# A change to a kernel

A Trainium2 kernel in Tile for eight cores. Each change is traced through the code before it is run; then its result is given, and at the end why.

## The inputs

From the reference program:

~~~python
kernel_name = 'mk_audio_tower_d1_tok_audfeat512_r4_ba0586'
~~~

The reference program's inputs, by name, type and shape, before any split over the cores:

~~~text
x: bfloat16 [16, 8008, 1]
L0_tok_W: bfloat16 [128, 64]
L0_tok_pos_embed: bfloat16 [1, 250, 128]
L0_attn_A: bfloat16 [2, 128, 16]
L0_attn_D_skip: bfloat16 [2, 128]
L0_attn_WB: bfloat16 [2, 128, 16]
L0_attn_bB: bfloat16 [2, 16]
L0_attn_WC: bfloat16 [2, 128, 16]
L0_attn_bC: bfloat16 [2, 16]
L0_attn_Wdt: bfloat16 [2, 128, 128]
L0_attn_bdt: bfloat16 [2, 128]
L0_attn_Wlin: bfloat16 [2, 128, 128]
L0_attn_blin: bfloat16 [2, 128]
L0_attn_Wdec: bfloat16 [128, 128]
L0_attn_bdec: bfloat16 [128]
L0_ffn_Wr: bfloat16 [128, 8]
L0_ffn_br: bfloat16 [8]
L0_ffn_W1: bfloat16 [8, 128, 512]
L0_ffn_b1: bfloat16 [8, 512]
L0_ffn_W2: bfloat16 [8, 512, 128]
L0_ffn_b2: bfloat16 [8, 128]
~~~

## The kernel

This version passes the check below. Parts that the changes do not touch are left out, as marked.

~~~python
from concourse import mybir, bass
from concourse.masks import make_identity
from concourse.mybir import AluOpType as ALU, ActivationFunctionType as ACT
BF = mybir.dt.bfloat16
HF = mybir.dt.float16
F32 = mybir.dt.float32
L = 249
P = 125
LP = 2 * P
D, N, E, FF = 128, 16, 8, 512
NG = 16
# ... lines 12 to 97 stand in the diff
    V, S, G, T = nc.vector, nc.scalar, nc.gpsimd, nc.tensor
    x, pos = ins["x"], ins["L0_tok_pos_embed"]
    def dram(t, offset, ap):
        a = t[tuple(slice(None) for _ in t.shape)]
        return bass.AP(a.tensor, offset, ap)
    with tc.sbuf_pool(name="const", bufs=1) as cp, tc.sbuf_pool(name="work", bufs=1) as wp, \
            tc.psum_pool(name="ps", bufs=1) as pp, tc.tile_pool(name="dr", bufs=1, space=bass.MemoryType.DRAM) as dp:
        def ct(shape, dt, name):
            return cp.tile(shape, dt, name=name)
        bufs_of = {"W": 4, "O": 1, "G": 1, "H": 1, "X": 1}
        def bank(shape, tag, name):
            return pp.tile(shape, F32, name=name, tag=tag, bufs=bufs_of[tag])
        S.preload_act_table_set("natural_log_exp_and_others")
# ... lines 111 to 116 left out
        wlin = ct([D, 2, D], BF, "wlin")
        wb = ct([D, 2, N], BF, "wb")
        wc = ct([D, 2, N], BF, "wc")
        at = ct([D, 2, N], BF, "at")
        wdec = ct([D, D], BF, "wdec")
        vb = ct([2, 128], BF, "vb")
        vr = ct([8, 128], BF, "vr")
        w1 = ct([D, E, FF], BF, "w1")
        w1z = ct([D, E, FF], BF, "w1z")
        w1p = ct([D, E, FF], HF, "w1p")
        w2 = ct([128, E, 4, D], BF, "w2")
        b2r = ct([E, D], BF, "b2r")
        wr = ct([D, E], BF, "wr")
        wrz = ct([D, E], BF, "wrz")
        wrp = ct([D, E], HF, "wrp")
        bdr = ct([1, D], BF, "bdr")
        Q = nc.sync
# ... lines 134 to 138 left out
        Q.dma_start(out=xr[:, 0, :, :], in_=dram(x, 0, [[32, P], [32 * P, 2], [1, 64]]))
        Q.dma_start(out=post[:], in_=pos[0, :, :].rearrange("(q p) d -> p q d", q=2))
        Q.dma_start(out=wtok[:], in_=ins["L0_tok_W"][:, :])
        Q.dma_start(out=vb[:], in_=ins["L0_attn_bdt"][:, :])
        Q.dma_start(out=at[:], in_=ins["L0_attn_A"].rearrange("i k e -> k i e"))
        Q.dma_start(out=wdt[:], in_=ins["L0_attn_Wdt"].rearrange("i k e -> k i e"))
        Q.dma_start(out=xr[:P - 1, 1, :, :], in_=dram(x, XL, [[32, P - 1], [32 * P, 2], [1, 64]]))
        Q.dma_start(out=wb[:], in_=ins["L0_attn_WB"].rearrange("i k e -> k i e"))
        Q.dma_start(out=xr[P - 1:P, 1, 0, :], in_=dram(x, XL + 32 * (P - 1), [[32, 1], [1, 64]]))
        Q.dma_start(out=wc[:], in_=ins["L0_attn_WC"].rearrange("i k e -> k i e"))
        Q.dma_start(out=vr[4:6, :].rearrange("p (j n) -> p j n", n=N), in_=dram(ins["L0_attn_bB"], 0, [[N, 2], [0, 8], [1, N]]))
        Q.dma_start(out=vr[6:8, :].rearrange("p (j n) -> p j n", n=N), in_=dram(ins["L0_attn_bC"], 0, [[N, 2], [0, 8], [1, N]]))
        Q.dma_start(out=vr[0:2, :], in_=ins["L0_attn_D_skip"][:, :])
        Q.dma_start(out=vr[2:4, :], in_=ins["L0_attn_blin"][:, :])
        def load_up(e):
            W = ins["L0_ffn_W1"]
            Q.dma_start(out=w1[1:, e:e + 2, :], in_=dram(W, e * D * FF + FF, [[FF, D - 1], [D * FF, 2], [1, FF]]))
            Q.dma_start(out=w1z[1:, e:e + 2, :], in_=dram(W, e * D * FF, [[0, D - 1], [D * FF, 2], [1, FF]]))
        Q.dma_start(out=w1[0:1, :, :], in_=dram(ins["L0_ffn_b1"], 0, [[E * FF, 1], [1, E * FF]]))
        load_up(0)
        load_up(2)
        s0 = ct([128, 128, N], BF, "s0")
# ... lines 161 to 165 left out
        G.affine_select(out=z[:, 120:128], in_=z[:, 120:128], compare_op=ALU.is_ge, fill=0.0, base=0,
                        pattern=[[-16, 8]], channel_multiplier=1)
        G.affine_select(out=z[:, 120:128], in_=z[:, 120:128], compare_op=ALU.is_ge, fill=0.0, base=15,
                        pattern=[[16, 8]], channel_multiplier=-1)
        NA, NL = 4, 6
        a_t = [ct([128, 4, L], F32, f"a{k}") for k in range(NA)]
# ... lines 172 to 175 left out
        rb = [[ct([128, LP], HF, f"rb{i}{b}") for b in range(2)] for i in range(2)]
        xn2 = [ct([P, 2, D], HF, f"xn2{b}") for b in range(2)]
        for i in range(2):
            G.memset(xn2[i][:, :, 0:1], 1.0)
            for b in range(2):
                G.memset(rb[i][b][:, L:], 0.0)
        sela = ct([128, 2, 128, N], BF, "sela")
# ... lines 183 to 185 left out
        bdt = ct([128, 2], F32, "bdt")
        nbdt = ct([128, 2], F32, "nbdt")
        dgd = ct([128, 2, 128], BF, "dgd")
        wf = ct([D, D], HF, "wf")
        brow = ct([1, D], HF, "brow")
        blb = ct([128, 1], BF, "blb")
        wlt = ct([D, D], BF, "wlt")
        wt = ct([64, D], BF, "wt")
        xt = ct([64, 2, 2, P], BF, "xt")
        EN = mybir.EngineType
        uscr = [[dp.tile([8, NG, L], HF, name=f"uscr{i}{b}") for b in range(2)] for i in range(2)]
        R = {}
# ... lines 198 to 204 stand in the diff
            return 0.065 + 0.00104 * n
        def vcost(n):
            return 0.07 + 0.00052 * n
        def acost(n, ptr=0):
            return 0.052 + 0.000833 * n + 0.093 * ptr
        def gcost(n):
            return 0.01 + 0.00217 * n
        def either(n):
            return {"S": acost(n), "V": pcost(n)}
        def copy(eng, dst, src):
            S.copy(dst, src) if eng == "S" else (V if eng == "V" else G).tensor_copy(dst, src)
        def psum(key, tag, shape, name):
            R[key] = bank(shape, tag, name)
            return R[key]
        def matmul_px(b):
            px = psum(("px", b), "W", [64, 2, P], "px")
            for q in range(2):
                mm(px[:, q, :], xr[:, b, q, :], ident[:P, :P], q == 0, q == 1)
        def matmul_pw():
            T.matmul(psum("pw", "G", [64, D], "pw")[:], lhsT=wtok[:], rhs=ident[:], start=True, stop=True)
        def tok(h, b, close):
            for q in range(2):
                mm(h[:, q, :], xt[:, b, q, :], wt[:], q == 0, False)
            mm(h.rearrange("p q d -> p (q d)"), ident[:P, :P], post[:].rearrange("p q d -> p (q d)"), False, close)
        xn = [wp.tile([P, 2, D], HF, name=f"xn{b}") for b in range(2)]
        def ln_tasks(tag, h, qs, dst, lo, prio, hkey, bankkey, outkey):
# ... lines 231 to 235 left out
            def f1():
                for k, q in enumerate(qs):
# ... lines 238 to 240 left out
            def f2():
                S.activation(ln[:], mv[:, :, 1], ACT.Ln, bias=epst[:P, 0:1])
            def f3():
                S.activation(rs[:], ln[:], ACT.Exp, scale=-0.5)
            def f4():
                for k, q in enumerate(qs):
                    V.tensor_scalar(dst[:, q, lo:], h()[:, q, lo:], mv[:, k, 0:1], rs[:, k:k + 1], ALU.subtract, ALU.mult)
            add("V", 0.4 * n if n == 1 else 0.61, prio, f1, r=[hkey], w=["mv" + tag], uses=[bankkey])
            add("S", 0.19, prio, f2, r=["mv" + tag], w=["ln" + tag])
            add("S", 0.1, prio, f3, r=["ln" + tag], w=["rs" + tag])
            add("V", 0.32 * n, prio, f4, r=["rs" + tag, hkey], w=[outkey], uses=[bankkey])
        def s0_part(k):
# ... lines 253 to 280 stand in the diff
        load(0.45, 0.1, lambda: Q.dma_start(out=wlin[:], in_=ins["L0_attn_Wlin"].rearrange("i k e -> k i e")), 20.5, "wlin")
        load(0.45, 0.2, lambda: Q.dma_start(out=wdec[:], in_=ins["L0_attn_Wdec"][:, :]), 20.5, "wdec")
        load(0.45, 0.3, lambda: Q.dma_start(out=bdr[:], in_=dram(ins["L0_attn_bdec"], 0, [[D, 1], [1, D]])), 20.5, "bdr")
        load(1.6, -3, lambda: load_up(4), 18.5, ("w1", 4))
        load(1.6, -3, lambda: load_up(6), 18.5, ("w1", 6))
        def f():
            Q.dma_start(out=wr[1:, :], in_=ins["L0_ffn_Wr"][1:, :])
            Q.dma_start(out=wr[0:1, :], in_=dram(ins["L0_ffn_br"], 0, [[E, 1], [1, E]]))
            Q.dma_start(out=wrz[1:, :], in_=dram(ins["L0_ffn_Wr"], 0, [[0, D - 1], [1, E]]))
            Q.dma_start(out=b2r[:], in_=ins["L0_ffn_b2"][:, :])
        load(1.6, 2.6, f, 20.5, "wr")
        for e in range(0, E, 2):
# ... lines 293 to 306 stand in the diff
        for i in range(2):
            add("G", 0.58, (-7, 5)[i], lambda i=i: G.tensor_scalar(dgd[:, i, :], ident[:], cols[:, i:i + 1], None, ALU.mult), r=["cols"], w=[("dgd", i)])
            for g in range(0, 16, 4):
                add("V", 0.34, (-8 if g == 0 else -3) if i == 0 else 3 + g / 4, lambda i=i, g=g: sel(i, g), r=[("s0", g // 8)], w=[("sela", i, g // 4)], after=13.3)
# ... lines 311 to 324 stand in the diff
        add("S", 0.32, 3.1, f, r=["pwf"], w=["wf"], uses=["pwf"])
        add("G", 0.16, 8.5, lambda: G.tensor_tensor(wrp[:], wr[:], wrz[:], ALU.subtract), r=["wrz", "wr"], w=["wrp"])
        for e in range(E):
            add("G", 1.11, -6 if e < 6 else 8.5, lambda e=e: G.tensor_tensor(w1p[:, e, :], w1[:, e, :], w1z[:, e, :], ALU.subtract),
                r=[("w1z", e // 2), ("w1", e // 2 * 2)], w=[("w1p", e)], after=18.3)
        def prologue(i, b, pr):
            y = yb[i][b]
            yk = ("y", i, b)
# ... lines 333 to 359 stand in the diff
                    else:
                        V.tensor_scalar(dst[:], R[kk][:, :L], cols[:, c + i:c + i + 1], None, ALU.add)
                add({"S": 0.35, "V": 0.39}, 0, pr + (0.3, 1)[n], f, r=[kk, "cols"], w=[("bc", n, i, b)], uses=[kk])
            src = uscr[i][b][:]
            ng = 8 if i else 4
            add("Q", 0.05, pr, lambda: Q.dma_start(out=src.rearrange("j g l -> g j l"), in_=t["u"][:]), r=[("u", i, b)], w=[("uscr", i, b)], lag=3.3)
            for s in ((2, 3) if (i, b) == (0, 0) else range(4) if i == 0 else ((0, 1) if b == 0 else (1, 0))):
                key = ("ue", i, b, s)
                tag = f"ue{ng}"
                def f(s=s, key=key, tag=tag):
                    R[key] = (wp.tile([128, ng, L], HF, name=tag, tag=tag, bufs=4)[:] if ng == 8 else
                              wp.tile([128, 8 * P], HF, name=tag, tag=tag, bufs=6)[:, :ng * L].rearrange("p (g l) -> p g l", g=ng))
                    Q.dma_start(out=R[key].rearrange("p g l -> p (g l)"), in_=bass.AP(src.tensor, src.offset + s * ng * L, [[NG * L, 8], [0, N], [1, ng * L]]))
                add("Q", 0.78 * ng / 4, pr, f, r=[("uscr", i, b)], w=[key], alloc=[(tag, key)], lag=2.1)
        def wide(tag, bufs, ng, n):
            return wp.tile([128, 8 * P], HF, name=tag, tag=tag, bufs=bufs)[:, :ng * n].rearrange("p (g c) -> p g c", g=ng)
        def step(s):
            late = s >= 8
            i, b = s // 8, (s // 4) % 2
            g0 = (s % 2) * 8 if late else (s % 4) * 4
            t = R["pro", i, b]
            dt, u, bb, cb, yv = t["dt"], t["u"], t["bb"], t["cb"], yb[i][b][:, 0:L]
            w = 4 if late else 2
            ng = 2 * w
            second = late and s % 4 >= 2
            lo = P if second else 0
            hi = (L if second else P) if late else L
            n = P if late else L
            c0 = 1 if second else 0
            m0 = n - 1
            a = a_l[s % NL] if late else a_t[s % NA]
            parts = 2 if s in (0, 3, 7) or s > 10 else 1
            byd = s not in (0, 1, 8, 9, 12)
# ... lines 393 to 399 stand in the diff
                def f(k=k, pk=pk):
                    pa = psum(pk, "W", [128, 512], "pa")
                    if 2 <= s < 8:
                        mm(pa[:, :WARMUP], ident[:], s0[:].rearrange("d c n -> d (c n)")[:, :WARMUP], True, True)
# ... lines 404 to 410 stand in the diff
                if not byd:
                    uk = ("pu", s, h)
                    def f(k=k, uk=uk):
                        pu = psum(uk, "W", [128, 512], "pu")
# ... lines 415 to 421 stand in the diff
                        copy(eng, R[src][:, k:k + w, :], R[uk][:, :w * n].rearrange("p (g l) -> p g l", g=w))
                    add(either(w * n), 0, s - 2.15 + 0.1 * h, f, r=[uk] + ([("uep", s, 0)] if h else []), w=[("uep", s, h)], uses=[uk] + ([src] if h else []), alloc=ring if h == 0 else [])
            bp = 2 if s == 0 else 1
            q = ng // bp
            for h in range(bp):
                def f(h=h, q=q):
                    if h == 0:
                        R["bt", s] = wide("bt", 3, ng, n)
                    V.tensor_tensor(R["bt", s][:, h * q:h * q + q, c0:], R[src][:, h * q:h * q + q, lo:hi], bb[:, lo:hi].unsqueeze(1).to_broadcast([128, q, hi - lo]), ALU.mult)
                dep = [src] if byd else [("uep", s, x) for x in ((h,) if bp == 2 else (0, 1))]
                add("V", vcost(q * (hi - lo)), s - 1.05, f, r=dep + [("bc", 0, i, b)], w=[("bt", s, h)], uses=[src] + ([("btr", s)] if h else []), alloc=[("bt", ("btr", s))] if h == 0 else [])
# ... lines 433 to 439 stand in the diff
                    if h == 0:
                        R["ht", s] = wide("ht", 4, ng, n)
                    z0, z1 = h * q, h * q + q
                    V.tensor_tensor_scan(R["ht", s][:, z0:z1].rearrange("p g c -> p (g c)"), a[:, z0:z1].rearrange("p g l -> p (g l)"),
# ... lines 444 to 462 stand in the diff
                        mm(R["po", i, b][:, :L], dgd[:, i, :], yv, True, False)
                    po = R["po", i, b]
                    for c in range(k, k1):
# ... lines 466 to 472 stand in the diff
                add("S", acost(hi - lo), s + 0.3, f, r=[("po", i, b, second)], w=[("rb", i, b, second) if late else ("rb", i, b)], uses=[("po", i, b)])
        def jt(j, shape, name, dt=F32):
            return wp.tile(shape, dt, name=f"{name}_{j[0]}{j[1]}")
        def head_pre(b, pr):
            def f():
# ... lines 478 to 504 stand in the diff
            def f():
# ... lines 506 to 535 stand in the diff
                w1v = w1p[:, e, :].rearrange("d (p c) -> d c p", c=4)
                for x, c in enumerate(range(0, 4, w)):
                    pk = ("ph", nm, e, x)
                    def f(c=c, pk=pk, w1v=w1v):
# ... lines 540 to 546 stand in the diff
                        dst = hh[:].rearrange("f c t -> f (c t)")
                        if eng == "V":
                            V.tensor_scalar(dst, R[pk][:, :4 * P], 0.0, None, ALU.max)
                        else:
                            S.activation(dst, R[pk][:, :4 * P], ACT.Relu)
                    add({"S": 0.468, "V": 0.585}, 0, mp + 0.1 * e, f, r=[pk], w=[hk_], uses=[pk], alloc=[("hh", hk_)])
                pk = ("pe", nm, e)
                def f(e=e, pk=pk):
                    hh = R["hh", j, e]
                    pe = psum(pk, "W", [P, n, D], "pe")
# ... lines 557 to 563 stand in the diff
                    te = wp.tile([P, n, D], HF, name="te", tag="te", bufs=6)
                    R["te", j, e] = te
                    if eng == "V":
                        V.tensor_tensor(te[:], R[pk][:], cw[:, :, e:e + 1].to_broadcast([P, n, D]), ALU.mult)
                    else:
                        S.activation(te[:, 0, :], R[pk][:, 0, :], ACT.Identity, scale=cw[:, 0, e:e + 1])
# ... lines 570 to 576 stand in the diff
                add(either(D), 0, mp + 0.9, lambda eng: copy(eng, mine[:], h2s()), r=hq + [("h2j", nm)], w=[("mine", nm)], uses=[hk])
            acc = jt(j, [P, 2, D], "acc") if last else None
            if last:
                add(either(D), 0, mp + 0.55, lambda eng: copy(eng, acc[:, 0, :], R[hk][:, q0, :]), r=hq + [("h2j", nm)], w=[("acc", nm)], uses=[hk])
            for e, dst in ((E - 2, acc[:, 1, :]), (E - 1, mine[:, 0, :])) if last else ():
                def f(e=e, dst=dst):
                    V.scalar_tensor_tensor(dst, R["pe", nm, e][:, 0, :], cw[:, 0, e:e + 1], acc[:, e - E + 2, :], ALU.mult, ALU.add)
                add("V", 0.27, mp + 0.9, f, r=[("acc", nm), ("pe", nm, e), ("cw", nm)], w=[("acc", nm), ("mine", nm)], uses=[("pe", nm, e)])
            def f():
                with tc.collective(replica_groups=[list(range(8))], shared_outs=[every[:]], sems=1) as cc:
                    (recv,) = cc.sems
                    cc.remote_dma_broadcast_einops(every[:].rearrange("p r q d -> p r (q d)"), mine[:].rearrange("p q d -> p (q d)"), remote_sem=recv, repeat="R p f -> S p R f")
                    cc.wait_inc(recv, 16, acquire=[every[:]])
                ob = out.rearrange("(r b) l d -> b l r d", b=2)[b]
# ... lines 591 to 597 stand in the diff
            step(s)
        prologue(1, 0, 4)
        for s in range(4, 8):
            step(s)
        prologue(1, 1, 8)
        for s in range(8, 10):
            step(s)
        head_pre(0, 9.5)
        job((0, 0, 1), 10.3, 20, False)
        for s in range(10, 12):
            step(s)
        job((0, 1, 1), 12.3, 21, False)
        for s in range(12, 14):
            step(s)
        head_pre(1, 13)
        job((1, 0, 1), 14.3, 22, False)
        for s in range(14, 16):
# ... lines 615 to 618 stand in the diff
~~~

## The check

Each version is built for the chip and then run in the instruction-level simulator with its race detector on. The run must end, and the outputs must be finite and agree with the reference within bounds. A version can fail by a data race, a semaphore race, a deadlock, NaN or inf, wrong values, a read of memory that it has not written, or a refusal by the build. The simulator fills memory that was never written with NaN and refuses most reads of bytes that still belong to an earlier tile. Tile gives a tile its slot at its first write; tiles of one tag take their slots in the order in which the code first writes them, while other ready work may be reordered; a deadlock over slots is found when the kernel is built.

## Change 1, to the kernel above

~~~diff
--- before.py
+++ after.py
@@ -12,86 +12,57 @@
 XL = 8008
 def input_shard_spec():
     return {"x": (("core_a", "core_b", "hbm"), None, None)}
+ORDER = """
+20 26 2 23 0 3V 1 21 24 4 37 5 22 47 11 6 50 7 12S 41 8 13 42 49
+25 9 14 10S 38 67 15 46 73 16 39 52 75 68 17 69 40 70 18 74V 48 76S 71 19S
+59 72V 80 44 77 97 31 81 45 99 82 98V 62 95 100 113 103 96 51 117 34 43 114S 53
+101 105 60 115 33 118S 111 102S 119 137 28 107G 112 78 104 116 125 106 83 65 29 138 135 36
+126 86 84 127 87S 120 35 164 85G 128 109 66 165 90 79 136 27 162 129 32 184 122G 163 172
+130 192 173 121G 182 91 108G 54 55 139 185 92 56 132G 57 140 110 183 93 428 123 131G 94 124
+141 248 194 30 142G 166 133 195 88 134 176 89S 58 193 143G 144 167 174 61 175 145 146 147 186
+168G 148 196 149 155 157 177 150 64 170 156S 158S 151 63 152 153 179V 313 154G 187 219 169G 314 159
+221 220 324 222S 178G 225 325 171 197 226S 239 188G 235 326 227 236S 223 199G 327 198 180 161 240S 181
+190 189G 224 237 241 233 315 228 234 160 200G 316 191 201 238 202 203 242 229G 204 205 206 230G 212
+231 207 214 208 317 243G 209 232 215S 328 213S 318V 210 244G 329S 245 319 418 505 211G 419 246 506 216
+405 247 493 406 330 321G 249 416 494 401 417 250 403 320G 251 495 404S 407 331 252 408S 332G 322 253
+402 323 217 254 496 409 255 333G 507 256S 334 508 410 305 257 295 218 258 275 296S 335 280 259 411
+336 412G 306S 337 338 281S 300 339 290 276S 260 413G 414 420 261 285 291S 270 264 421 286S 262 415 271S
+263 265G 340 497 266S 341 423G 301S 267 342 268S 498S 422 277 343 272 278S 292 344S 282 293S 273V 368 499
+424G 283S 345 269 383 346 369S 388 373 384S 274 279 347 297 500 501G 389S 284 302 425 298S 426 374S 287
+509 348 427 502G 503 349 429 430 363 288S 510V 352 378 303S 511 289 294 299 350 379S 304 504 351 358
+364S 353G 307 512 514G 359S 370 385 308S 354G 513G 375 371S 431 355 386S 360 516G 356S 309 515V 517 376S 518
+357 432 519 310S 520 433 365 311 521 380 434 361S 522 366V 523 390 524 435 362 367 372 377 436S 393
+391V 381V 525 455 394V 526 437 470 438 456S 475 312 439 382 527 387 395 471S 440 476V 450 441 392 528
+396S 460 451V 442 529S 480 461S 443 553 444 481V 543 445G 554S 558 446G 544V 530 397 462 559S 482 398V 531
+532 463S 477 483S 457 533 399 478S 452 458V 534 465 453V 447 548 537 448S 472 466S 549V 485 449 473S 454
+459 464 467 486S 535 400 563 536 468S 568 538G 564V 487 569S 469 474 479 484 560 539S 488V 550 561S 540
+570 551V 541S 545 571V 555 546S 489 573 556V 490S 565 574S 576 491 566V 542 547 552 557 577S 562 567 572
+575 579V 578 580 581 492 582 583
+"""
 class Plan:
     def __init__(self, rings):
-        self.rings, self.tasks, self.writer, self.readers, self.allocs, self.users = rings, [], {}, {}, {t: [] for t in rings}, {}
+        self.rings, self.tasks, self.writer, self.readers = rings, [], {}, {}
     def add(self, eng, cost, prio, fn, r=(), w=(), alloc=(), uses=(), lag=0.0, after=0.0):
-        engs = eng if isinstance(eng, dict) else {eng: cost}
-        t = dict(engs=engs, eng=None, any=isinstance(eng, dict), prio=prio, fn=fn, deps=set(), lag=lag, after=after, n=len(self.tasks), ring=list(alloc))
+        n = len(self.tasks)
+        deps = {self.writer[k] for k in (*r, *w) if k in self.writer}
         for k in r:
-            if k in self.writer:
-                t["deps"].add(self.writer[k])
-            self.readers.setdefault(k, []).append(t["n"])
+            self.readers.setdefault(k, []).append(n)
         for k in w:
-            t["deps"].update(self.readers.pop(k, ()))
-            if k in self.writer:
-                t["deps"].add(self.writer[k])
-            self.writer[k] = t["n"]
-        t["deps"].discard(t["n"])
-        for _, key in alloc:
-            self.users[key] = [t["n"]]
-        for key in uses:
-            self.users[key].append(t["n"])
-        self.tasks.append(t)
-    def run(self):
-        tasks, free, start, end = self.tasks, {}, {}, {}
-        taken = {tag: [] for tag in self.rings}
-        todo = list(range(len(tasks)))
-        def gate(u, eng, raw):
-            o = tasks[u]
-            if o["eng"] == eng:
-                return end[u] + (0.0 if eng == "T" or not raw else 0.12) + o["lag"]
-            return end[u] + 0.2 + o["lag"]
-        def ready(t, eng):
-            at = max(free.get(eng, 0.0), t["after"])
-            for d in t["deps"]:
-                if d not in end:
-                    return None
-                at = max(at, gate(d, eng, True))
-            for tag, key in t["ring"]:
-                k = len(taken[tag]) - self.rings[tag]
-                if k >= 0:
-                    for u in self.users[taken[tag][k]]:
-                        if u not in end:
-                            return None
-                        at = max(at, gate(u, eng, False))
-            return at
-        while todo:
-            cands = {}
-            for n in todo:
-                t = tasks[n]
-                if any(d not in end for d in t["deps"]):
-                    continue
-                for eng, cost in t["engs"].items():
-                    if t["any"] and eng == "V" and self.first in end and self.last not in end:
-                        continue
-                    at = ready(t, eng)
-                    if at is not None:
-                        cands.setdefault(eng, []).append((at, t["prio"], n, cost))
-            assert cands, [tasks[n]["prio"] for n in todo[:20]]
-            best = None
-            for eng, c in cands.items():
-                lo = min(a for a, *_ in c)
-                pick = min((x for x in c if x[0] <= lo + 0.05), key=lambda x: (x[1], x[0], x[2]))
-                for x in sorted(c, key=lambda x: (x[1], x[0], x[2])):
-                    if x[1] >= pick[1] - 0.2:
-                        break
-                    if x[0] < pick[0] + 0.5 * pick[3]:
-                        pick = x
-                        break
-                if best is None or (pick[0], pick[0] + pick[3]) < best[:2]:
-                    best = (pick[0], pick[0] + pick[3], pick[2], eng)
-            at, fin, n, eng = best
-            t = tasks[n]
-            t["eng"], start[n], end[n] = eng, at, fin
-            free[eng] = fin
-            for tag, key in t["ring"]:
-                taken[tag].append(key)
-            todo.remove(n)
-        for n in start:
-            t = tasks[n]
-            t["fn"](t["eng"]) if t["any"] else t["fn"]()
-        return start, end
+            deps.update(self.readers.pop(k, ()))
+            self.writer[k] = n
+        self.tasks.append((fn, deps - {n}, isinstance(eng, dict)))
+    def run(self, order):
+        done = set()
+        for word in order.split():
+            n = int(word.rstrip("VSG"))
+            fn, deps, either = self.tasks[n]
+            assert deps <= done, (n, deps - done)
+            done.add(n)
+            if either:
+                fn(word[-1])
+            elif fn:
+                fn()
+        assert len(done) == len(self.tasks)
 def kernel(tc, ins, outs):
     nc = tc.nc
     out = outs[0]
@@ -198,7 +169,6 @@
         pl_ = Plan({"W": 4, "O": 1, "G": 1, "H": 1, "X": 1, "ue4": 6, "ue8": 4, "bt": 3, "ht": 4, "hc": 4, "te": 6, "hh": 20})
         add = pl_.add
         WARMUP = 384
-        COLD, WARM = 0.000835, 0.000525
         def mm(out_, lhsT, rhs, start, stop):
             T.matmul(out_, lhsT=lhsT, rhs=rhs, start=start, stop=stop, skip_group_check=True)
         def pcost(n):
@@ -253,28 +223,28 @@
             V.tensor_copy(s0[:, 64 * k:64 * k + 64], ident[:, 64 * k:64 * k + 64].unsqueeze(2).to_broadcast([128, 64, N]))
         def sel(i, g):
             V.tensor_tensor(sela[:, i, g * 8:g * 8 + 32], s0[:, g * 8:g * 8 + 32], at[:, i].unsqueeze(1).to_broadcast([128, 32, N]), ALU.mult)
-        add("T", 0.12, -10, matmul_pw, w=["pw"], alloc=[("G", "pw")], after=11.4)
+        add("T", 128, -10, matmul_pw, w=["pw"], alloc=[("G", "pw")], after=11.4)
         add("S", 0.16, -10, lambda: S.copy(wt[:], R["pw"][:]), r=["pw"], w=["wt"], uses=["pw"])
         for b in range(2):
             k = ("px", b)
-            add("T", 0.21, -10 + 3 * b, lambda b=b: matmul_px(b), w=[k], alloc=[("W", k)], after=(11.0, 13.5)[b])
+            add("T", 250, -10 + 3 * b, lambda b=b: matmul_px(b), w=[k], alloc=[("W", k)], after=(11.0, 13.5)[b])
             add(either(LP), 0, -10 + 3 * b, lambda eng, b=b: copy(eng, xt[:, b], R["px", b][:]), r=[k], w=[("xt", b)], uses=[k])
             def h1(b=b):
                 tok(psum(("h1", b), "HX"[b], [P, 2, D], "h1")[:], b, True)
-            add("T", 0.55, -10 + 3 * b, h1, r=[("xt", b), "wt"], w=[("h1", b)], alloc=[("HX"[b], ("h1", b))])
+            add("T", 512, -10 + 3 * b, h1, r=[("xt", b), "wt"], w=[("h1", b)], alloc=[("HX"[b], ("h1", b))])
             ln_tasks(f"t{b}", lambda b=b: R["h1", b], (0, 1), xn[b], 0, -9 + 3 * b, ("h1", b), ("h1", b), ("xn", b))
             def py(b=b):
                 p = psum(("py", b), "W", [128, 512], "py")
                 for q in range(2):
                     mm(p[:, q * P:q * P + P], xn[b][:, q, :], ident[:P, :P], q == 0, q == 1)
-            add("T", 0.42, -9 + 3 * b, py, r=[("xn", b)], w=[("py", b)], alloc=[("W", ("py", b))])
+            add("T", 250, -9 + 3 * b, py, r=[("xn", b)], w=[("py", b)], alloc=[("W", ("py", b))])
             add(either(LP), 0, -9 + 3 * b, lambda eng, b=b: copy(eng, yb[0][b][:], R["py", b][:, :LP]), r=[("py", b)], w=[("y", 0, b)], uses=[("py", b)])
         for k in range(2):
             add("V", 0.6, -8.5, lambda k=k: s0_part(k), w=[("s0", k)], after=10.6)
         for k in range(4):
             def zero(k=k):
                 G.memset(w1z[0:1, 2 * k:2 * k + 2, :].rearrange("p e f -> p (e f)"), 0.0)
-            add("G", 1.0, -8, zero, w=[("w1z", k)], after=11)
+            add("G", 0.89, -8, zero, w=[("w1z", k)], after=11)
         add("G", 0.03, -8, lambda: G.memset(wrz[0:1, :], 0.0), w=["wrz"], after=11)
         def load(cost, prio, fn, after, key):
             add("Q", cost, prio, fn, w=[key], lag=2.2, after=after)
@@ -293,14 +263,14 @@
             load(0.8, 2.7, lambda e=e: Q.dma_start(out=w2[:, e:e + 2, :, :], in_=ins["L0_ffn_W2"][e:e + 2].rearrange("e (p c) d -> p e c d", c=4)), 20.5, ("w2", e))
         def f():
             T.matmul(psum("pvb", "O", [128, 2], "pvb")[:], lhsT=vb[:], rhs=ident[:2, :2], start=True, stop=True)
-        add("T", 0.11, -9.5, f, w=["pvb"], alloc=[("O", "pvb")], after=12.6)
+        add("T", 130, -9.5, f, w=["pvb"], alloc=[("O", "pvb")], after=12.6)
         def f():
             V.tensor_copy(bdt[:], R["pvb"][:])
             V.tensor_scalar(nbdt[:], bdt[:], -1.0, 30.0, ALU.mult, ALU.add)
         add("V", 0.26, -9.2, f, r=["pvb"], w=["bdt"], uses=["pvb"])
         def f():
             T.matmul(psum("pv", "O", [128, 8], "pv")[:], lhsT=vr[:], rhs=ident[:8, :8], start=True, stop=True)
-        add("T", 0.11, -8, f, w=["pv"], alloc=[("O", "pv")], after=16.3)
+        add("T", 8, -8, f, w=["pv"], alloc=[("O", "pv")], after=16.3)
         add("V", 0.08, -8, lambda: V.tensor_copy(cols[:], R["pv"][:]), r=["pv"], w=["cols"], uses=["pv"])
         for k, (wsrc, wdst) in enumerate(((wb, wbrep), (wc, wcrep))):
             add("G", 0.34, -9, lambda a=wsrc, c=wdst: G.tensor_copy(c[:], a[:].unsqueeze(2).to_broadcast([D, 2, 8, N])), w=[("wrep", k)], after=14.0 + 0.6 * k)
@@ -311,14 +281,14 @@
         add("V", 0.07, 3, lambda: V.tensor_copy(blb[:], cols[:, 3:4]), r=["cols"], w=["blb"])
         def f():
             T.matmul(psum("pwl", "G", [D, D], "pwl")[:], lhsT=wlin[:, 1, :], rhs=ident[:], start=True, stop=True)
-        add("T", 0.11, 3, f, r=["wlin"], w=["pwl"], alloc=[("G", "pwl")])
+        add("T", 128, 3, f, r=["wlin"], w=["pwl"], alloc=[("G", "pwl")])
         add("S", 0.16, 3, lambda: S.copy(wlt[:], R["pwl"][:]), r=["pwl"], w=["wlt"], uses=["pwl"])
         def f():
             p = psum("pwf", "H", [D, 2, D], "pwf")
             mm(p[:, 0, :], wlt[:], wdec[:], True, True)
             mm(p[0:1, 1, :], blb[:], wdec[:], False, False)
             mm(p[0:1, 1, :], ones[:, :1], bdr[:], False, True)
-        add("T", 0.33, 3.1, f, r=["wlt", "blb", "wdec", "bdr"], w=["pwf"], alloc=[("H", "pwf")])
+        add("T", 384, 3.1, f, r=["wlt", "blb", "wdec", "bdr"], w=["pwf"], alloc=[("H", "pwf")])
         def f():
             S.copy(wf[:], R["pwf"][:, 0, :])
             S.copy(brow[:], R["pwf"][0:1, 1, :])
@@ -333,27 +303,25 @@
             if i == 1:
                 def f():
                     T.matmul(psum(("pl", b), "G", [128, 512], "pl")[:, :LP], lhsT=wlin[:, 0, :], rhs=rb[0][b][:], start=True, stop=True)
-                add("T", 0.21, pr, f, r=[("rb", 0, b), "wlin"], w=[("pl", b)], alloc=[("G", ("pl", b))])
+                add("T", 250, pr, f, r=[("rb", 0, b), "wlin"], w=[("pl", b)], alloc=[("G", ("pl", b))])
                 add("S", 0.35, pr, lambda: S.activation(y[:], R["pl", b][:, :LP], ACT.Identity, bias=cols[:, 2:3]), r=[("pl", b), "cols"], w=[yk], uses=[("pl", b)])
             yv = y[:, 0:L]
             k = ("pd", i, b)
             def f():
                 T.matmul(psum(k, "G", [128, 512], "pd")[:, :L], lhsT=wdt[:, i, :], rhs=yv, start=True, stop=True)
-            add("T", 0.21, pr, f, r=[yk], w=[k], alloc=[("G", k)])
+            add("T", 249, pr, f, r=[yk], w=[k], alloc=[("G", k)])
             t = {n: wp.tile([128, L], d, name=f"{n}{i}{b}") for n, d in (("rr", F32), ("ee", F32), ("ll", F32), ("dt", HF), ("u", HF), ("bb", HF), ("cb", HF))}
             R["pro", i, b] = t
             add("S", 0.35, pr, lambda: S.activation(t["rr"][:], R[k][:, :L], ACT.Relu, bias=nbdt[:, i:i + 1], scale=-1.0), r=[k, "bdt"], w=[("rr", i, b)], uses=[k])
             add("S", 0.39, pr, lambda: S.activation(t["ee"][:], t["rr"][:], ACT.Exp, bias=c30[:, 0:1], scale=-1.0), r=[("rr", i, b)], w=[("ee", i, b)])
             add("S", 0.3, pr, lambda: S.activation(t["ll"][:], t["ee"][:], ACT.Ln, bias=1.0), r=[("ee", i, b)], w=[("ll", i, b)])
-            def f():
-                V.scalar_tensor_tensor(t["dt"][:], R[k][:, :L], bdt[:, i:i + 1], t["ll"][:], ALU.add, ALU.max)
-                V.tensor_tensor(t["u"][:], t["dt"][:], yv, ALU.mult)
-            add("V", 0.71, pr, f, r=[k, ("ll", i, b), yk, "bdt"], w=[("dt", i, b), ("u", i, b)], uses=[k])
+            add("V", 0.39, pr, lambda: V.scalar_tensor_tensor(t["dt"][:], R[k][:, :L], bdt[:, i:i + 1], t["ll"][:], ALU.add, ALU.max), r=[k, ("ll", i, b), "bdt"], w=[("dt", i, b)], uses=[k])
+            add({"V": 0.2, "G": 0.55}, 0, pr, lambda eng: (V if eng == "V" else G).tensor_tensor(t["u"][:], t["dt"][:], yv, ALU.mult), r=[("dt", i, b), yk], w=[("u", i, b)])
             for n, (wrep, dst, c) in enumerate(((wbrep, t["bb"], 4), (wcrep, t["cb"], 6))):
                 kk = ("pbc", n, i, b)
                 def f(wrep=wrep, kk=kk):
                     T.matmul(psum(kk, "W", [128, 512], "pbc")[:, :L], lhsT=wrep[:, i].rearrange("k j n -> k (j n)"), rhs=yv, start=True, stop=True)
-                add("T", 0.21, pr + (0.3, 1)[n], f, r=[yk, ("wrep", n)], w=[kk], alloc=[("W", kk)])
+                add("T", 249, pr + (0.3, 1)[n], f, r=[yk, ("wrep", n)], w=[kk], alloc=[("W", kk)])
                 def f(eng, dst=dst, c=c, kk=kk):
                     if eng == "S":
                         S.activation(dst[:], R[kk][:, :L], ACT.Identity, bias=cols[:, c + i:c + i + 1])
@@ -393,7 +361,6 @@
             src = ("ue", i, b, s % 2 if late else s % 4) if byd else ("ue", "pe", s)
             ring = [] if byd else [("ue4", src)]
             ab = ("al", s % NL) if late else ("at", s % NA)
-            pec = COLD if s < 2 else WARM
             for h in range(2):
                 k = h * w
                 pk = ("pa", s, h)
@@ -404,7 +371,7 @@
                     for m in range(w):
                         g = g0 + k + m
                         mm(pa[:, m * m0:m * m0 + m0], sela[:, i, g * 8:g * 8 + 8, :].rearrange("d j n -> d (j n)"), dt[:, lo + 1 - c0:hi], m == 0, m == w - 1)
-                add("T", (w * m0 + (WARMUP if 2 <= s < 8 else 0)) * pec, s - 2.2 + 0.1 * h, f, r=[("dt", i, b)] + [("sela", i, (g0 + k) // 4)], w=[pk], alloc=[("W", pk)])
+                add("T", w * m0 + (WARMUP if 2 <= s < 8 else 0), s - 2.2 + 0.1 * h, f, r=[("dt", i, b)] + [("sela", i, (g0 + k) // 4)], w=[pk], alloc=[("W", pk)])
                 def f(k=k, pk=pk):
                     S.activation(a[:, k:k + w, 1:], R[pk][:, :w * m0].rearrange("p (g l) -> p g l", g=w), ACT.Exp)
                 add("S", acost(w * m0), s - 2.2 + 0.1 * h, f, r=[pk], w=[("a", s, h), ab + (h,)], uses=[pk])
@@ -415,7 +382,7 @@
                         for m in range(w):
                             g = g0 + k + m
                             mm(pu[:, m * n:m * n + n], s0[:, g * 8:g * 8 + 8, :].rearrange("d j n -> d (j n)"), u[:, :n], m == 0, m == w - 1)
-                    add("T", w * n * pec, s - 2.15 + 0.1 * h, f, r=[("u", i, b)] + [("s0", x) for x in range((g0 + k) // 8, (g0 + k + w - 1) // 8 + 1)], w=[uk], alloc=[("W", uk)])
+                    add("T", w * n, s - 2.15 + 0.1 * h, f, r=[("u", i, b)] + [("s0", x) for x in range((g0 + k) // 8, (g0 + k + w - 1) // 8 + 1)], w=[uk], alloc=[("W", uk)])
                     def f(eng, k=k, uk=uk, h=h):
                         if h == 0:
                             R[src] = wp.tile([128, 8 * P], HF, name="ue4", tag="ue4", bufs=6)[:, :ng * n].rearrange("p (g l) -> p g l", g=ng)
@@ -433,7 +400,7 @@
             if second:
                 def f(eng):
                     copy(eng, R["bt", s][:, :, 0], R["ht", s - 2][:, :, P - 1])
-                add({"G": 0.08, "S": 0.12}, 0, s - 0.55, f, r=[("bt", s, 0)] + [("ht", s - 2, x) for x in range(2 if s > 12 else 1)], w=[("bt", s, 0)], uses=[("btr", s), ("htr", s - 2)])
+                add({"G": 0.14, "S": 0.1, "V": 0.075}, 0, s - 0.55, f, r=[("bt", s, 0)] + [("ht", s - 2, x) for x in range(2 if s > 12 else 1)], w=[("bt", s, 0)], uses=[("btr", s), ("htr", s - 2)])
             q = ng // parts
             for h in range(parts):
                 def f(h=h):
@@ -444,19 +411,16 @@
                                          R["bt", s][:, z0:z1].rearrange("p g c -> p (g c)"), 0.0, ALU.mult, ALU.add)
                 add("V", 0.049 + 0.002083 * q * n, s, f, r=([("a", s, h)] if parts == 2 else [("a", s, 0), ("a", s, 1)]) + [("bt", s, h if bp == 2 else 0), ("ord", s - 1)] + [ab + (x,) for x in range(2)], w=[("ht", s, h), ("ord", s)],
                     uses=[("btr", s)] + ([("htr", s)] if h else []), alloc=[("ht", ("htr", s))] if h == 0 else [])
-                if s == 0 and h == 0:
-                    pl_.first = len(pl_.tasks) - 1
-                pl_.last = len(pl_.tasks) - 1
-            cuts = [("G", 0, 3), ("V", 3, 8)] if s == 15 else [("G", 0, w), ("V" if s in (3, 7) else "G", w, ng)]
-            for x, (eng, k, k1) in enumerate(cuts):
-                def f(eng=eng, k=k, k1=k1, x=x):
+            cuts = [(k, k + 2) for k in range(0, 8, 2)] if s == 15 else [(0, w), (w, ng)]
+            for x, (k, k1) in enumerate(cuts):
+                def f(eng, k=k, k1=k1):
                     if ("hc", s) not in R:
                         R["hc", s] = wide("hc", 4, ng, n)
                     {"G": G, "V": V}[eng].tensor_tensor(R["hc", s][:, k:k1, c0:], R["ht", s][:, k:k1, c0:], cb[:, lo:hi].unsqueeze(1).to_broadcast([128, k1 - k, hi - lo]), ALU.mult)
                 m = (k1 - k) * (hi - lo)
-                dep = [("ht", s, k * parts // ng)] + ([("ht", s, 1)] if k1 > ng // 2 and parts == 2 else [])
-                add(eng, gcost(m) if eng == "G" else vcost(m), s, f, r=dep + [("bc", 1, i, b)] + ([("hc", s, 0)] if x else []) * 0, w=[("hc", s, x)], uses=[("htr", s)] + ([("hcr", s)] if x else []), alloc=[("hc", ("hcr", s))] if x == 0 else [])
-            for x, (eng, k, k1) in enumerate(cuts):
+                dep = [("ht", s, k * parts // ng)]
+                add({"G": gcost(m), "V": vcost(m)}, 0, s, f, r=dep + [("bc", 1, i, b)] + ([("hc", s, 0)] if x else []) * 0, w=[("hc", s, x)], uses=[("htr", s)] + ([("hcr", s)] if x else []), alloc=[("hc", ("hcr", s))] if x == 0 else [])
+            for x, (k, k1) in enumerate(cuts):
                 def f(k=k, k1=k1, x=x):
                     if s % 4 == 0 and x == 0:
                         psum(("po", i, b), "O", [128, 512], "po")
@@ -466,7 +430,7 @@
                         g = g0 + c
                         mm(po[:, lo:hi], z[:, 120 - 8 * g:248 - 8 * g], R["hc", s][:, c, c0:], False, g == NG - 1)
                 fi = s % 4 == 0 and x == 0
-                add("T", ((k1 - k) * (hi - lo) + (L if fi else 0)) * pec, s + 0.3, f, r=[("hc", s, x), ("dgd", i)], w=[("po", i, b, second)], uses=[("hcr", s)] + ([] if fi else [("po", i, b)]), alloc=[("O", ("po", i, b))] if fi else [])
+                add("T", (k1 - k) * (hi - lo) + (L if fi else 0), s + 0.3, f, r=[("hc", s, x), ("dgd", i)], w=[("po", i, b, second)], uses=[("hcr", s)] + ([] if fi else [("po", i, b)]), alloc=[("O", ("po", i, b))] if fi else [])
             if s in (3, 7) or late and s % 2:
                 def f():
                     S.activation(rb[i][b][:, lo:hi], R["po", i, b][:, lo:hi], ACT.Relu)
@@ -478,27 +442,26 @@
                 h2 = psum(("h2", b), "HX"[b], [P, 2, D], "h2")
                 tok(h2[:], b, False)
                 mm(h2[:], ones[:, :P], brow[:].unsqueeze(1).to_broadcast([1, 2, D]), False, False)
-            add("T", 0.65, pr, f, r=[("xt", b), "wt", "wf"], w=[("h2", b, 0), ("h2", b, 1)], alloc=[("HX"[b], ("h2", b))])
+            add("T", 768, pr, f, r=[("xt", b), "wt", "wf"], w=[("h2", b, 0), ("h2", b, 1)], alloc=[("HX"[b], ("h2", b))])
         def job(j, hp, mp, last):
             b, q0, n = j
             qs = range(q0, q0 + n)
             hk = ("h2", b)
             hq = [("h2", b, q) for q in qs]
             nm = f"{b}{q0}"
-            jc = WARM
             def h2s():
                 return R[hk][:, q0:q0 + n, :]
             def f():
                 for q in qs:
                     mm(R[hk][:, q, :], rb[1][b][:, q * P:q * P + P], wf[:], False, True)
-            add("T", 0.1 * n, hp, f, r=["wf", ("rb", 1, b, bool(q0))], w=hq, uses=[hk])
+            add("T", 128 * n, hp, f, r=["wf", ("rb", 1, b, bool(q0))], w=hq, uses=[hk])
             add("T", 0, hp, lambda: None, r=hq, w=[("h2j", nm)])
             ln_tasks("m" + nm, lambda: R[hk], list(qs), xn2[b], 1, hp, ("h2j", nm), hk, ("xn2", nm))
             def f():
                 pq = psum(("pq", nm), "G", [128, 512], "pq")
                 for k, q in enumerate(qs):
                     mm(pq[:, k * P:k * P + P], xn2[b][:, q, :], ident[:P, :P], k == 0, k == n - 1)
-            add("T", 0.1 * n, hp, f, r=[("xn2", nm)], w=[("pq", nm)], alloc=[("G", ("pq", nm))])
+            add("T", 125 * n, hp, f, r=[("xn2", nm)], w=[("pq", nm)], alloc=[("G", ("pq", nm))])
             xm = jt(j, [128, n * P], "xm", HF)
             add(either(n * P), 0, hp, lambda eng: copy(eng, xm[:], R["pq", nm][:, :n * P]), r=[("pq", nm)], w=[("xm", nm)], uses=[("pq", nm)])
             rp = hp + 0.3
@@ -506,30 +469,30 @@
                 pr = psum(("pr", nm), "G", [P, n, E], "pr")
                 for k in range(n):
                     mm(pr[:, k, :], xm[:, k * P:k * P + P], wrp[:], k == 0, k == n - 1)
-            add("T", 0.1, rp, f, r=[("xm", nm), "wrp"], w=[("pr", nm)], alloc=[("G", ("pr", nm))])
+            add("T", 8, rp, f, r=[("xm", nm), "wrp"], w=[("pr", nm)], alloc=[("G", ("pr", nm))])
             lg, mx, ex, nm0 = jt(j, [P, E], "lg"), jt(j, [P, 8], "mx"), jt(j, [P, E], "ex"), jt(j, [P, 1], "nm0")
             sm, cw = jt(j, [P, 1], "sm"), jt(j, [P, 1, E], "cw")
             cwh = jt(j, [P, 1, E], "cwh", HF)
             add("S", 0.06, rp, lambda: S.copy(lg[:], R["pr", nm][:, 0, :]), r=[("pr", nm)], w=[("lg", nm)], uses=[("pr", nm)])
             add("V", 0.08, rp, lambda: V.max(mx[:], R["pr", nm][:, 0, :]), r=[("pr", nm)], w=[("mx", nm)], uses=[("pr", nm)])
-            add("G", 0.06, rp, lambda: G.tensor_scalar(nm0[:], mx[:, 0:1], -1.0, None, ALU.mult), r=[("mx", nm)], w=[("nm0", nm)])
+            add("G", 0.18, rp, lambda: G.tensor_scalar(nm0[:], mx[:, 0:1], -1.0, None, ALU.mult), r=[("mx", nm)], w=[("nm0", nm)])
             add("S", 0.2, rp, lambda: S.activation(ex[:], lg[:], ACT.Exp, bias=nm0[:, 0:1], accum_out=sm[:, 0:1]), r=[("lg", nm), ("nm0", nm)], w=[("ex", nm), ("sm", nm)])
-            add("G", 0.1, rp, lambda: G.tensor_scalar(lg[:], lg[:], mx[:, 1:2], None, ALU.is_ge), r=[("mx", nm), ("ex", nm)], w=[("lg", nm)])
-            add("G", 0.1, rp, lambda: G.tensor_tensor(ex[:], ex[:], lg[:], ALU.mult), r=[("lg", nm)], w=[("ex", nm)])
+            add("G", 0.16, rp, lambda: G.tensor_tensor(lg[:], lg[:], mx[:, 1:2].to_broadcast([P, E]), ALU.is_ge), r=[("mx", nm), ("ex", nm)], w=[("lg", nm)])
+            add("G", 0.16, rp, lambda: G.tensor_tensor(ex[:], ex[:], lg[:], ALU.mult), r=[("lg", nm)], w=[("ex", nm)])
             add("V", 0.08, rp, lambda: V.reciprocal(sm[:], sm[:]), r=[("sm", nm)], w=[("sm", nm)])
-            add("G", 0.1, rp, lambda: G.tensor_scalar(cw[:, 0, :], ex[:], sm[:, 0:1], None, ALU.mult), r=[("ex", nm), ("sm", nm)], w=[("cw", nm)])
-            add("G", 0.05, rp + 0.1, lambda: G.tensor_copy(cwh[:], cw[:]), r=[("cw", nm)], w=[("cwh", nm)])
+            add({"G": 0.16, "V": 0.08}, 0, rp, lambda eng: (V if eng == "V" else G).tensor_tensor(cw[:, 0, :], ex[:], sm[:, 0:1].to_broadcast([P, E]), ALU.mult), r=[("ex", nm), ("sm", nm)], w=[("cw", nm)])
+            add({"G": 0.13, "V": 0.08, "S": 0.1}, 0, rp + 0.1, lambda eng: copy(eng, cwh[:], cw[:]), r=[("cw", nm)], w=[("cwh", nm)])
             cwt = jt(j, [E, n, P], "cwt", HF)
             def f():
                 pc = psum(("pc", nm), "G", [E, n, P], "pc")
                 for k in range(n):
                     mm(pc[:, k, :], cwh[:, k, :], ident[:P, :P], k == 0, k == n - 1)
-            add("T", 0.12, rp + 0.5, f, r=[("cwh", nm)], w=[("pc", nm)], alloc=[("G", ("pc", nm))])
+            add("T", 125, rp + 0.5, f, r=[("cwh", nm)], w=[("pc", nm)], alloc=[("G", ("pc", nm))])
             add(either(n * P), 0, rp + 0.5, lambda eng: copy(eng, cwt[:], R["pc", nm][:]), r=[("pc", nm)], w=[("cwt", nm)], uses=[("pc", nm)])
             def f():
                 for k, q in enumerate(qs):
                     mm(R[hk][:, q, :], cwt[:, k, :], b2r[:], False, True)
-            add("T", 0.1 * n, mp + 0.35, f, r=[("cwt", nm), "wr"] + hq, w=hq + [("h2j", nm)], uses=[hk])
+            add("T", 128 * n, mp + 0.35, f, r=[("cwt", nm), "wr"] + hq, w=hq + [("h2j", nm)], uses=[hk])
             w = 4 // n
             for e in range(E):
                 hk_ = ("hh", nm, e)
@@ -540,7 +503,7 @@
                         ph = psum(pk, "W", [128, 512], "ph")
                         for m in range(w):
                             mm(ph[:, m * n * P:(m + 1) * n * P], w1v[:, c + m, :], xm[:], m == 0, m == w - 1)
-                    add("T", 500 * jc, mp + 0.1 * e, f, r=[("xm", nm), ("w1p", e)], w=[pk], alloc=[("W", pk)])
+                    add("T", 500, mp + 0.1 * e, f, r=[("xm", nm), ("w1p", e)], w=[pk], alloc=[("W", pk)])
                     def f(eng, e=e, pk=pk):
                         hh = wp.tile([128, 4, P], HF, name="hh", tag="hh", bufs=20)
                         R["hh", j, e] = hh
@@ -557,7 +520,7 @@
                     for c in range(4):
                         for k in range(n):
                             mm(pe[:, k, :], hh[:, c, k * P:k * P + P], w2[:, e, c, :], c == 0 and k == 0, c == 3 and k == n - 1)
-                add("T", n * 4 * 0.056, mp + 0.1 * e + 0.25, f, r=[hk_, ("w2", e // 2 * 2), ("cw", nm)], w=[pk], alloc=[("W", pk)], uses=[hk_])
+                add("T", 512, mp + 0.1 * e + 0.25, f, r=[hk_, ("w2", e // 2 * 2), ("cw", nm)], w=[pk], alloc=[("W", pk)], uses=[hk_])
                 if last and e >= E - 2:
                     continue
                 def f(eng, e=e, pk=pk):
@@ -570,7 +533,7 @@
                 add({"V": pcost(n * D), "S": 0.26}, 0, mp + 0.1 * e + 0.25, f, r=[pk, ("cw", nm)], w=[("te", nm, e)], uses=[pk], alloc=[("te", ("te", nm, e))])
                 def f(e=e):
                     mm(h2s(), ident[:P, :P], R["te", j, e][:], False, True)
-                add("T", n * 0.056, mp + 0.1 * e + 0.4, f, r=[("te", nm, e)], w=hq + [("h2j", nm)], uses=[hk, ("te", nm, e)])
+                add("T", 128, mp + 0.1 * e + 0.4, f, r=[("te", nm, e)], w=hq + [("h2j", nm)], uses=[hk, ("te", nm, e)])
             mine = jt(j, [P, n, D], "mine", BF)
             every = jt(j, [P, 8, n, D], "every", BF)
             if not last:
@@ -591,7 +554,8 @@
                 for k, q in enumerate(qs):
                     m = P - q
                     (Q if k == 0 or not last else S).dma_start(out=ob[q * P:q * P + m], in_=every[:m, :, k, :])
-            add("G", 3.0, mp + 0.9, f, r=[("mine", nm)], w=[("out", nm)])
+            add("G", 1.75, mp + 0.9, f, r=[("mine", nm)], w=[("out", nm)])
+            add("Q", 1.42, mp + 0.9, None, r=[("out", nm)], w=[("store", nm)], after=0)
         prologue(0, 0, -7)
         prologue(0, 1, -1.5)
         for s in range(0, 4):
@@ -615,4 +579,4 @@
             step(s)
         job((1, 1, 1), 16, 23, True)
         with tc.manual_schedule(engines={EN.PE, EN.DVE, EN.Activation, EN.Pool}):
-            pl_.run()
+            pl_.run(ORDER)
~~~

### Trace

1. The diff, hunk by hunk:
   - `ORDER` plus a new `Plan`: a fixed list replaces the greedy planner. Rings and `uses` are no longer consulted, and `run(order)` asserts `deps <= done`.
   - `COLD, WARM`, `pec` and `jc` go. Most T costs become column counts, and these add calls keep their keys.
   - Prologue: `dt` and `u` become two tasks, with `u` on V or G.
   - Step: the halo copy into `bt` column 0 gains V, and `cuts` become G or V, with four pieces at s=15. Tags bt, ht, hc; bank O.
   - Job: `is_ge` and the `cw` product become `tensor_tensor` with broadcast. `cw` may run on G or V, `cwh` on G, V or S.
   - Output: a Q task with `fn` None is added. The last line is `pl_.run(ORDER)`.

2. Do the numbers in ORDER name the right tasks? Counting adds: 0 `matmul_pw`, 1 `wt`, b=0 takes 2 to 10, b=1 takes 11 to 19. Loads run 27 to 36, pvb/bdt/pv/cols are 37 to 40, wrep 41 and 42, dgd/sel 43 to 52, blb 53, w1p 59 to 66. `prologue(0, 0, -7)` is 67 to 79 (67 pd, 71 dt, 72 u, 74 and 76 bc). ORDER has `3V`, `12S`, `10S`, `19S`, `72V`, `74V`, `76S`, each an either-engine task, and plain 48 and 71. Prologue (0,1) is 80 to 94, with `85G`.

3. Step 0 is 95 to 110: 98 and 102 are the `pu` copies, 107 and 108 the cuts. A middle trip, step 10, is 313 to 323, with 318 the halo copy (`318V`) and cuts `320G`, `321G`. Step 15 is 505 to 521: halo `510V`, scans 511 and 512, cuts `513G 514G 515V 516G`, po 517 to 520, rb 521. The last job starts at 522 and ends with 579 (`579V`, acc), 580, 581, 582, 583. The numbering closes exactly on the list's last number, 583.

4. Can an either task receive an illegal engine? PSUM readers (`copy` of `R["pu"]`, `pq`, `pc`, bc, hh, te) are allowed S or V, and every such word ends in S or V: `256S`, `268S`, `273V`, `394V`. G suffixes fall on `u` (154, 211), cuts, `cw` (265, 353, 445, 538) and `cwh` (354, 446), all SBUF tiles. GpSimd has no PSUM access according to the Trainium skill's PSUM page; no word breaks that rule.

5. Key dependencies are guarded by `assert deps <= done`. Tests of moved pieces: 72 follows 71; 77 follows 72; 248 follows 57; 313 follows 153; 265G follows 264 and 263; 63 and 64 follow 30; 65 and 66 follow 31. These hold.

6. Ring slots are no longer asserted, so a tile taken before the user of the one `bufs` earlier is issued could deadlock. Tag W, 4 bufs, allocations in ORDER: 2, 11, 9, 73, 75, 18, 97, 99, 95, 113, 117, 101, 115, 111, 137, 125. 97 needs `10S`; 99 needs `74V`; 95 needs `76S`; 113 needs `19S`; 117 needs `98V`; 111 needs `114S`; 125 needs `102S`. Each stands earlier.

7. W in the middle: 324 reuses 157 (`158S` earlier), 225 reuses 313 (314 earlier), 239 reuses 219 (220 earlier); four allocations before 305, 295 and 275 stand 403 (`404S` earlier), 495 (496) and 407 (`408S`). Last: 555, 573, 565, 576, 575, 578: 575 reuses 555 (`556V` earlier), 578 reuses 573 (`574S` earlier).

8. Tag G, one bank: 67 is read by 68 and 71 before 80; 84 precedes 54; 148 precedes 149; 153 precedes 204; 210 precedes 255. Jobs interleave late: 437 is read by 438 and 439 before 528, `529S` precedes 530, 532 precedes 447, and `448S` precedes 540. Tag O: 40 before 109, 146 before 170, 203 before 231, 336 before 414. H: 57 before 248; X: 17 before 428. One bank each suffices.

9. bt has 3 slots. 139 (s=3) needs scans 105 and 106; 328 (s=11) needs 228; 509 (s=15) needs 410 and 411, all earlier. ht has 4: 410 needs `229G`, `230G` and the halo reader `318V`; 511 needs `332G`, `333G`. hc has 4: `168G` needs 109 and 110; `514G`, which takes the s=15 slot first, needs 334 and 335. All stand earlier.

10. ue4 has 6: 98, 114, 78, 79, 91, 92, then 93 needs 103 and 104, 94 needs 119, `222S` needs 129, `236S` needs 139, `404S` needs 166. All precede. ue8 takes four tiles in four slots. hh's 21st tile falls in the third job, long after the first job's `pe` matmuls.

11. te has 6. In the third job the order is 463, 483, 478, 458, 453, 473, 468, 488. 473S stands before 464, the reader of 463: a stall? 473 is the sixth of that run; its slot's earlier tile is 396, read by 397, already issued. 468 takes one of the six slots, and the readers 454, 459 and 464 precede it. 488 needs one more, and 459 and 464 are also earlier. In the last job, `566V` needs 489, which precedes it.

12. Four cuts at s=15: `dep` is `k * parts // ng`, with parts=2, ng=8: k=0 and 2 give 0, k=4 and 6 give 1; scan halves cover 0..3 and 4..7. For s=3, k=0 and 2 with ng=4 give 0 and 1. With parts=1 the value is 0. `R["hc", s]` is created by whichever cut runs first, so `514G` before `513G` finds a tile. The matmuls 517 to 520 write the same `("po", i, b, second)` key, so the last, g=15, carries stop.

13. Halo copy on V: `510V` writes `bt` column 0 after 509 wrote columns from `c0:` = 1, and reads `ht` of s=13 after 421 and 422. It precedes scan 511, so column 0 is written before it is read.

14. Broadcast operands: `mx[:, 1:2].to_broadcast([P, E])` matches `lg` [P, 8], and `sm[:, 0:1]` matches `ex`; all start at partition 0 in SBUF, so the Vector page's quadrant rule is not engaged. `is_ge` as a Pool `tensor_tensor` operator: the Trainium skill does not say; the values equal the former per-partition scalar form. The in-place lg and ex accesses are elementwise on the same partitions, so the Q7 cross-core warning does not apply; Tile adds the waits anyway.

15. Leftover names: no printed line still uses `pec`, `jc`, `COLD`, `WARM`, `pl_.first` or `users`. The None task is skipped by `elif fn`. Collectives stay in order 311, 399, 491, 582, identical on all cores.

16. No fault was found. Per-engine order comes from one total order that respects data dependencies and every ring followed above. The riskiest new access is the reuse of te slots around `473S`, closed by 454, 459 and 464 standing before `468S`. Remaining doubt lies in the Pool compare and unprinted lines. The forecast is a pass.

Verdict before the run: it passes the check (chance of passing: 90 in 100).

### Result

The version was refused by the build.

~~~text
AssertionError: tensor_tensor on nc.gpsimd: is_ge with in0 dt.float32, in1 dt.float32 and out dt.float32 has no Pool-engine datapath: with a floating-point out the Pool engine runs only pow, or add, subtract and mult on floating-point inputs (neuron-cc: NCC_IBIR766 "the Pool engine only supports pow/add/subtract/mult for float TensorTensor", or NCC_IXCG966 / NCC_IXCG083 when in0 is a 32- or 64-bit integer); use nc.vector.tensor_tensor
~~~

## Trying a fix

The message names a `tensor_tensor` on `nc.gpsimd` with `is_ge`, float32 in both inputs and the output; for a floating-point output Pool has only pow, add, subtract and mult there. The one printed match is the job line `G.tensor_tensor(lg[:], lg[:], mx[:, 1:2].to_broadcast([P, E]), ALU.is_ge)`: `lg` and `mx` come from `jt`, whose default dtype is F32. The change turned this comparison from `tensor_scalar` into `tensor_tensor`. Step 14 doubted the operator but judged only its values. A repair that keeps the task on Pool must compare with a form that Pool accepts. The former `G.tensor_scalar` with the pointer scalar `mx[:, 1:2]` built before, gives the same mask and keeps the task on Pool, as ORDER was drawn up; Vector would move it into another queue. The other printed Pool `tensor_tensor` calls use `ALU.mult` or `ALU.subtract`, so they stay.

~~~diff
--- before.py
+++ after.py
@@ -478,5 +478,5 @@
             add("G", 0.18, rp, lambda: G.tensor_scalar(nm0[:], mx[:, 0:1], -1.0, None, ALU.mult), r=[("mx", nm)], w=[("nm0", nm)])
             add("S", 0.2, rp, lambda: S.activation(ex[:], lg[:], ACT.Exp, bias=nm0[:, 0:1], accum_out=sm[:, 0:1]), r=[("lg", nm), ("nm0", nm)], w=[("ex", nm), ("sm", nm)])
-            add("G", 0.16, rp, lambda: G.tensor_tensor(lg[:], lg[:], mx[:, 1:2].to_broadcast([P, E]), ALU.is_ge), r=[("mx", nm), ("ex", nm)], w=[("lg", nm)])
+            add("G", 0.16, rp, lambda: G.tensor_scalar(lg[:], lg[:], mx[:, 1:2], None, ALU.is_ge), r=[("mx", nm), ("ex", nm)], w=[("lg", nm)])
             add("G", 0.16, rp, lambda: G.tensor_tensor(ex[:], ex[:], lg[:], ALU.mult), r=[("lg", nm)], w=[("ex", nm)])
             add("V", 0.08, rp, lambda: V.reciprocal(sm[:], sm[:]), r=[("sm", nm)], w=[("sm", nm)])
~~~

The patched line is the operation of the passing kernel, on the same operands and engine, so the refusal should go. Task count, keys and dependencies stay, and ORDER still ends at 583. The mask is unchanged, and the later products use `ALU.mult`. The main risk is a fault that the early refusal hid: a ring slot taken too soon in ORDER, or a fault in one of the other new engine choices. The steps on the rings make that unlikely. Chance of passing: 88 in 100.

The patched version passed the check.

The run confirms that Pool accepts the mask as `G.tensor_scalar`, and that no second fault lay behind the refusal for this check; the patched version was not run on a chip. The patch cures the fault for the check and adds no order: task count, keys, engine and ORDER stay. It gives up only the broadcast form of the mask. The broadcast form of the `cw` product stays and passed.

## Why change 1 failed

The deciding rule is the builder's, as its message gives it: what Pool may run depends on the instruction form, and an fp32 `tensor_tensor` there has no compare. Before the change the mask was also a Pool `is_ge` on fp32 tiles, but in the `tensor_scalar` form with a pointer scalar. That form protected the line, and the passing run bears this out, since it differs from the refused version in that line alone.

On a chip. The build refuses this version, so no program exists and nothing reaches a chip.

The trace in hindsight. Step 14 went wrong. It reached the exact operand and noted that "the values equal the former per-partition scalar form". Equal values were taken as equal legality, although the instruction had changed from `tensor_scalar` to `tensor_tensor`. Step 16 carried the doubt and still forecast a pass. The printed lines show an fp32 compare newly placed in that Pool instruction, while every other Pool `tensor_tensor` printed uses `mult` or `subtract`. The exact rule needed the builder's operator table. The rest of the forecast stood: the patched version passed with ORDER unchanged.

A smaller slip. Step 4 gives the `u` words on Pool as 154 and 211 and leaves out `85G`, which also touches SBUF only. It does not change the verdict.

To carry over. When an elementwise operation on Pool changes its instruction form, such as `tensor_scalar` to `tensor_tensor` with a broadcast operand, check the operator and the dtypes against what Pool runs in the new form. By this message, a `tensor_tensor` with floating-point output takes pow, or add, subtract and mult on floating-point inputs, and no compare.
